# A change to a kernel

A Trainium2 kernel in raw Bass. Each change is traced through the code before it is run; then its result is given, and at the end why.

## The inputs

From the reference program:

~~~python
kernel_name = 'mk_flamingo_gated_d1_seqx_r4_c52ec3'
~~~

The reference program's inputs, by name, type and shape:

~~~text
x: float32 [32, 128, 256]
ctx_1024: float32 [32, 128, 256]
g_xattn: float32 [1]
g_ffn: float32 [1]
L0_xattn_wq_w: float32 [256, 256]
L0_xattn_wq_b: float32 [256]
L0_xattn_wk_w: float32 [256, 256]
L0_xattn_wk_b: float32 [256]
L0_xattn_wv_w: float32 [256, 256]
L0_xattn_wv_b: float32 [256]
L0_xattn_fo_w: float32 [256, 256]
L0_xattn_fo_b: float32 [256]
L0_ffn_weight: float32 [256, 256]
~~~

## The kernel

This version passes the check below. Parts that the changes do not touch are left out, as marked.

~~~python
from contextlib import ExitStack
import concourse.bass as bass
from concourse import mybir
F32 = mybir.dt.float32
F32R = mybir.dt.float32r
ALU = mybir.AluOpType
ACT = mybir.ActivationFunctionType
AX_X = mybir.AxisListType.X
P = 128
HEADS = 16
GROUP = 4
# ... lines 12 to 21 stand in the diff
    HD = D // HEADS
    KC = D // P
    NT = B
    NG = NT // GROUP
    N = GROUP * L
    SQ = 4
    R = N // 8
    HV = HD + 1
    assert L == P and D == KC * P and HD == 16 and HEADS == 16 and NT % GROUP == 0 and R == 64
    STEPS = NT + LAG["ffn"]
    with ExitStack() as es:
        def sb(name, shape, dt=F32):
            return es.enter_context(nc.sbuf_tensor(name, shape, dt))
        def ps(name):
            return es.enter_context(nc.psum_tensor(name, [P, 512], F32))
        def sem(name):
            return es.enter_context(nc.semaphore(name))
# ... lines 39 to 45 stand in the diff
        x1_t = sb("x1_t", [P, 2, 2, KC * L], F32R)
        nat = sb("nat", [P, 6, N])
        q_z = sb("q_z", [P, 2, 2, HEADS, R])
        k_z = sb("k_z", [P, 2, GROUP, HEADS, R])
        v_z = sb("v_z", [P, 2, GROUP, HV, R])
        shifted = sb("shifted", [P, 2, 256])
        probs_t = sb("probs_t", [P, 2, 16, 2, HEADS])
        row_max = sb("row_max", [P, 16])
        recip = sb("recip", [P, 16])
        attn = sb("attn", [P, 256])
        attn_t = sb("attn_t", [P, 2, HEADS, R])
        attn_in = sb("attn_in", [P, 2, KC, N])
        stats = sb("stats", [P, 4, 6])
        mv = sb("mv", [P, 4, 2])
        ln_c = sb("ln_c", [P, 4, 3])
        neg_half = sb("neg_half", [P, 1])
        ident = sb("ident", [P, P])
        ones_f = sb("ones_f", [P, P])
        in_class = sb("in_class", [P, 8])
        is_low = sb("is_low", [P, 1])
        half_bias = sb("half_bias", [P, 2])
        wq_t = sb("wq_t", [P, 2, KC, D], F32R)
        wk_t = sb("wk_t", [P, 2, KC, D], F32R)
        wv_t = sb("wv_t", [P, 2, KC, D], F32R)
        wo_t = sb("wo_t", [P, KC * D])
        wf_t = sb("wf_t", [P, KC * D], F32R)
        bo_row = sb("bo_row", [P, D])
        bo_gated = sb("bo_gated", [P, D])
        bias_col = sb("bias_col", [P, 3 * KC])
        gates = sb("gates", [P, 2])
        gates_t = sb("gates_t", [P, 2])
        scal = sb("scal", [P, 8])
        p_tr = ps("p_tr")
        p_proj = [ps("p_proj0"), ps("p_proj1")]
        p_score = ps("p_score")
        p_tx = ps("p_tx")
        p_value = ps("p_value")
        p_out = ps("p_out")
        p_ffn = ps("p_ffn")
        p_turn, p_x1t = p_tx[:, 0:256], p_tx[:, 256:512]
        w_loaded = sems("w_loaded", 5)
# ... lines 87 to 93 stand in the diff
        k_stacked = sems("k_stacked", 2)
        v_stacked = sems("v_stacked", 2)
# ... lines 96 to 102 stand in the diff
        wo_ordered = sem("wo_ordered")
        w_transposed = sem("w_transposed")
        w_hi = sem("w_hi")
        abs_summed = sem("abs_summed")
        abs_total = sem("abs_total")
        setup_chain = sem("setup_chain")
        w_ready = sem("w_ready")
        gates_tanh = sem("gates_tanh")
        bo_ready = sem("bo_ready")
        stats1 = sem("stats1")
        mv1 = sem("mv1")
        stats2 = sem("stats2")
        mv2 = sem("mv2")
        ln1_chain = sem("ln1_chain")
        ln2_chain = sem("ln2_chain")
        xn_ready = sem("xn_ready")
        x1n_ready = sem("x1n_ready")
        bias_added = sem("bias_added")
        xc_turned = sem("xc_turned")
        xc_hi = sem("xc_hi")
        xc_lo = sem("xc_lo")
# ... lines 124 to 129 left out
        exp_done = sem("exp_done")
# ... lines 131 to 134 left out
        out_done = sem("out_done")
        x1_ready = sem("x1_ready")
        x1_turned = sem("x1_turned")
        x1_hi = sem("x1_hi")
        x1_lo = sem("x1_lo")
        ffn_done = sem("ffn_done")
        y_ready = sem("y_ready")
        weights = [wq, wk, wv, wo, wf]
        w_raw = [attn_t[:, i // 2, 8 * (i % 2):8 * (i % 2) + 8, :].rearrange("p i r -> p (i r)").rearrange(
# ... lines 144 to 151 stand in the diff
            if dram is attn_dram:
                return dram[g:g + 1, :, :].rearrange("a p m -> (a p m)")
            n = NT // 2 // NG
            return dram[n * g:n * g + n, :, :, :].rearrange("a m p r -> (a m p r)")
        def chunk_rows(dram, g, c):
            return scratch(dram, g).rearrange("(k c p r) -> c p k r", k=8, c=KC, r=R)[c, :, :, :]
        def class_rows(dram, g, first, n):
            return scratch(dram, g).rearrange("(n f) -> n f", n=P)[first:first + n, :]
        def at(s, stage):
            n = s - LAG[stage]
            return n if 0 <= n < NT else None
        def begun(s, stage):
            return max(0, min(NT, s - LAG[stage] + 1))
        block = es.enter_context(nc.Block())
        @block.sync
        def _(sp):
            def load_x(t):
# ... lines 169 to 180 stand in the diff
                for i, b in enumerate((bq, bk, bv)):
                    for c in range(KC):
                        if i < 2:
                            col = b.rearrange("(i c d a) -> c d i a", c=KC, i=HEADS, a=1)[c, :, :, :]
                        else:
                            col = b[c * P:c * P + P].rearrange("(p a) -> p a", a=1)
                        sp.dma_start(bias_col[:, KC * i + c:KC * i + c + 1], col,
                                     allow_slow_non_contiguous=True).then_inc(bias_loaded, 16)
            def load_gates():
                sp.dma_start(bo_row[:, :], bo.rearrange("(a d) -> a d", a=1).to_broadcast([P, D])
                             ).then_inc(gates_loaded, 16)
                for i, g in enumerate((g_xattn, g_ffn)):
                    sp.dma_start(gates[:, i:i + 1],
                                 g.rearrange("(a d) -> a d", a=1).to_broadcast([P, 1])).then_inc(gates_loaded, 16)
            def read_q(g):
                sp.wait_ge(nat_written[0], 32 * (g + 1))
                if g >= 2:
                    sp.wait_ge(scored, GROUP * (g - 1))
                else:
                    sp.wait_ge(q_zeroed, g + 1)
                for a in range(2):
                    sp.dma_start(q_z[64 * a:64 * a + 64, g % 2, a, :, :].rearrange("p i r -> p (i r)"),
                                 class_rows(q_dram, g, 64 * a, 64)).then_inc(q_stacked[g % 2], 16)
            def read_k(g):
                sp.wait_ge(nat_written[1], 32 * (g + 1))
# ... lines 206 to 212 stand in the diff
                        sp.dma_start(k_z[h:h + 16, g % 2, b, :, :].rearrange("p i r -> p (i r)"),
                                     class_rows(k_dram, g, h, 16)).then_inc(k_stacked[g % 2], 16)
            def read_v(g):
                sp.wait_ge(nat_written[2], 32 * (g + 1))
                if g >= 2:
                    sp.wait_ge(value_done, GROUP * (g - 1))
                else:
                    sp.wait_ge(v_zeroed, 6 * (g + 1))
                for b in range(GROUP):
                    sp.dma_start(v_z[32 * b:32 * b + 32, g % 2, b, 0:HD, :].rearrange("p d r -> p (d r)"),
                                 class_rows(v_dram, g, 32 * b, 32)).then_inc(v_stacked[g % 2], 16)
            def write_attn(g):
                sp.wait_ge(attn_turned, GROUP * (g + 1))
                sp.dma_start(attn_dram[g, :, :], attn_t[:, g % 2, :, :].rearrange("p i r -> p (i r)")
                             ).then_inc(attn_written, 16)
            def read_attn(g):
                sp.wait_ge(attn_written, 16 * (g + 1))
                if g >= 2:
                    sp.wait_ge(out_done, GROUP * (g - 1))
                for c in range(KC):
                    sp.dma_start(attn_in[:, g % 2, c, :].rearrange("p (k r) -> p k r", r=R),
                                 chunk_rows(attn_dram, g, c)).then_inc(attn_loaded[g % 2], 16)
            def store(f):
# ... lines 236 to 261 stand in the diff
            load_weight(0)
            load_x(1)
            load_x(2)
            load_c(2)
            load_x(3)
            load_c(3)
            load_biases()
            for s in range(STEPS + 1):
                step(s)
            for i in range(4):
                sp.wait_ge(y_stored[i], 16 * (NT // 4))
        @block.gpsimd
        def _(pool):
            pool.memset(ident[:, :], 0.0).then_inc(const_ready, 1)
# ... lines 276 to 278 left out
            pool.affine_select(out=ident[:, :], in_=ident[:, :], compare_op=ALU.not_equal, fill=1.0, base=0,
# ... lines 280 to 286 left out
            def layer_norm(chain, src, dst, slot, t):
                c = ln_c[:, slot, :]
                nc.gpsimd.tensor_scalar(c[:, 0:1], mv[:, slot, 1:2], LN_EPS, None, ALU.add).then_inc(chain, 1)
# ... lines 290 to 292 left out
                nc.gpsimd.tensor_scalar(c[:, 2:3], mv[:, slot, 0:1], c[:, 1:2], -1.0, ALU.mult, ALU.mult
                                        ).then_inc(chain, 1)
                pool.wait_ge(chain, 3 * t + 3)
                return nc.gpsimd.tensor_scalar(dst, src, c[:, 1:2], c[:, 2:3], ALU.mult, ALU.add)
            def add_bias(o):
                if o == 0:
                    pool.wait_ge(bo_ready, 1)
                pool.wait_ge(xn_ready, o + 1)
                nc.gpsimd.tensor_tensor(x_all[:, o % SLOTS, :], x_all[:, o % SLOTS, :], bo_gated[:, :], ALU.add
                                        ).then_inc(bias_added, 1)
            def step(s):
                t = at(s, "ln1")
                if t is not None:
                    pool.wait_ge(mv1, t + 1)
                    pool.wait_ge(x_loaded[t % 8], 16 * (t // 8 + 1))
                    if t >= 2:
                        pool.wait_ge(xc_turned, t - 1)
                    layer_norm(ln1_chain, x_all[:, t % SLOTS, :], xn[:, t % 2, :], t % 2, t).then_inc(xn_ready, 1)
                o = at(s, "out")
                if o is not None:
                    pool.wait_ge(mv2, o + 1)
                    pool.wait_ge(x1_ready, o + 1)
                    if o >= 2:
                        pool.wait_ge(x1_turned, o - 1)
                    layer_norm(ln2_chain, x_all[:, o % SLOTS, :], x1n[:, o % 2, :], 2 + o % 2, o).then_inc(x1n_ready, 1)
                o = s + 2 - LAG["out"]
# ... lines 319 to 325 stand in the diff
        def _(act):
            def load_c(t):
                act.dma_start(c_in[:, t, :], ctx[t, :, :]).then_inc(c_loaded[t], 16)
            def load_weight(i):
                act.dma_start(w_raw[i], weights[i].rearrange("(c p) d -> p c d", p=P)).then_inc(w_loaded[i], 16)
# ... lines 331 to 337 stand in the diff
                src = w_bank[i][:, :]
                to = w[:, 0, :, :].rearrange("p c d -> p (c d)")
                if i < 2:
                    src = head_minor(src)
                    to = to.rearrange("p (c d i) -> p c d i", c=KC, i=HEADS)
                act.activation(to, src, ACT.Copy, scale=scale).then_inc(w_hi, 1)
            def weights_of():
                act.wait_ge(w_transposed, 4)
                act.activation(wo_t[:, :], w_bank[3][:, :], ACT.Copy).then_inc(w_hi, 1)
                act.wait_ge(gates_loaded, 48)
                act.activation(gates_t[:, :], gates[:, :], ACT.Tanh).then_inc(gates_tanh, 1)
                act.wait_ge(w_loaded[4], 16)
                act.activation(shifted[:, :, :].rearrange("p s q -> p (s q)"),
                               w_raw[4].rearrange("p c d -> p (c d)"), ACT.Abs,
                               accum_out=scal[:, 0:1]).then_inc(abs_summed, 1)
# ... lines 353 to 356 left out
            def keep_chunk(g, c):
                i = 6 * g + c
                act.wait_ge(projected, i + 1)
                if i == 0:
                    act.wait_ge(dve_const, 2)
                    act.wait_ge(bias_loaded, 16 * 3 * KC)
                if g > 0:
                    act.wait_ge(nat_written[c // KC], 32 * g)
                src, to = p_proj[i % 2][:, :], nat[:, c, :]
                if c < 2 * KC:
                    src = src.rearrange("p (q h y) -> p h q y", q=SQ, h=8)
                    to = to.rearrange("p (h q y) -> p h q y", q=SQ, h=8)
                else:
                    src = src.rearrange("p (w h y) -> p h w y", w=8, h=8)
                    to = to.rearrange("p (h w y) -> p h w y", w=8, h=8)
                act.activation(to, src, ACT.Identity, bias=bias_col[:, c:c + 1]).then_inc(nat_ready, 1)
                write_chunk(g, c)
            def step(s):
                t = at(s, "turn")
                if t is not None:
                    g = t // GROUP
                    act.wait_ge(xc_turned, t + 1)
# ... lines 379 to 388 stand in the diff
                    if e == 0:
                        act.wait_ge(dve_const, 4)
                        act.wait_ge(w_ready, 3 * KC + 1)
                    if e >= 2:
                        act.wait_ge(value_done, e - 1)
                    for half in range(2):
# ... lines 395 to 420 stand in the diff
        def _(dve):
            def fill_v(slot, half):
                dve.memset(v_z[:, slot, 2 * half:2 * half + 2, :, :], 0.0).then_inc(v_zeroed, 1)
            def ones_v(slot):
# ... lines 425 to 434 stand in the diff
                        src = src.rearrange("p (i d) -> p d i", i=HEADS)
                        hi, lo = (v.rearrange("p (d i) -> p d i", i=HEADS) for v in (hi, lo))
                    dve.scalar_tensor_tensor(out=lo, in0=src, scalar=scale, in1=hi.bitcast(F32),
                                             op0=ALU.mult, op1=ALU.subtract).then_inc(w_ready, 1)
            def small_constants():
                dve.wait_ge(bias_loaded, 16 * 3 * KC)
                dve.tensor_scalar(bias_col[:, 0:KC], bias_col[:, 0:KC], q_scale, None, ALU.mult).then_inc(dve_const, 1)
                dve.wait_ge(const_ready, 6)
                dve.tensor_reduce(is_low[:, :], in_class[:, :].rearrange("p (b s) -> p s b", s=2)[:, 1:2, :], AX_X,
                                  ALU.add).then_inc(setup_chain, 1)
                dve.wait_ge(setup_chain, 1)
                dve.tensor_scalar(half_bias[:, 0:1], is_low[:, :], MASKED, None, ALU.mult).then_inc(dve_const, 1)
                dve.tensor_scalar(half_bias[:, 1:2], is_low[:, :], -1.0, -MASKED, ALU.add, ALU.mult
                                  ).then_inc(dve_const, 1)
            def order_wo():
                dve.wait_ge(w_loaded[3], 16)
                dve.tensor_copy(wo_raw.rearrange("p c (d i) -> p c d i", i=HEADS),
                                w_raw[3].rearrange("p c (i d) -> p c d i", i=HEADS)).then_inc(wo_ordered, 1)
            def ternary_weights():
                dve.wait_ge(gates_tanh, 1)
# ... lines 455 to 461 stand in the diff
                dve.tensor_scalar(scal[:, 3:4], scal[:, 1:2], -0.5, None, ALU.mult).then_inc(setup_chain, 1)
                dve.tensor_tensor(scal[:, 4:5], scal[:, 1:2], gates_t[:, 1:2], ALU.mult).then_inc(setup_chain, 1)
                dve.wait_ge(setup_chain, 5)
                dve.wait_ge(w_transposed, 5)
                above, below = (probs_t[:, i, :, :, :].rearrange("p k x i -> p (k x i)") for i in range(2))
                dve.tensor_scalar(above, w_bank[4][:, :], scal[:, 2:3], None, ALU.is_gt).then_inc(setup_chain, 1)
                dve.tensor_scalar(below, w_bank[4][:, :], scal[:, 3:4], None, ALU.is_lt).then_inc(setup_chain, 1)
# ... lines 469 to 479 stand in the diff
                    dve.wait_ge(scored, e + 1)
                    dve.tensor_reduce(row_max[:, :], scores, AX_X, ALU.max).then_inc(max_done, 1)
                    dve.wait_ge(max_done, e + 1)
                    if e >= 2:
                        dve.wait_ge(probs_turned, e - 1)
# ... lines 485 to 524 stand in the diff
                    dve.wait_ge(value_done, v + 1)
                    dve.reciprocal(recip[:, :].rearrange("p (k a) -> p k a", a=1), out3[:, :, HD:HV]
                                   ).then_inc(recip_done, 1)
                    dve.wait_ge(recip_done, v + 1)
                    dve.tensor_tensor(attn[:, :].rearrange("p (k d) -> p k d", d=HD), out3[:, :, 0:HD],
                                      recip[:, :].rearrange("p (k a) -> p k a", a=1).to_broadcast([P, 16, HD]),
                                      ALU.mult).then_inc(attn_kept, 1)
                    g = v // GROUP
                    dve.wait_ge(attn_kept, v + 1)
                    if v == 0:
                        dve.wait_ge(w_transposed, 5)
                    if g >= 2:
# ... lines 537 to 556 stand in the diff
            for s in range(STEPS + 1):
                step(s)
        @block.tensor
        def _(pe):
            def turn_weight(i):
                pe.wait_ge(w_loaded[i], 16)
                if i == 3:
                    pe.wait_ge(wo_ordered, 1)
                w = wo_raw if i == 3 else w_raw[i]
                for kc in range(KC):
                    for oc in range(KC):
                        o = kc * D + oc * P
                        last = pe.transpose(w_bank[i][:, o:o + P], w[:, oc, kc * P:kc * P + P], ident[:, :])
                last.then_inc(w_transposed, 1)
            def scores(e):
                g, u = e // GROUP, e % GROUP
                if u == 0:
# ... lines 574 to 580 stand in the diff
                for s2 in range(2):
                    for sl in range(2):
                        for sq in range(SQ):
                            r = 16 * sq + 8 * sl + 4 * s2 + u
                            last = pe.matmul(cols[32 * sq:32 * sq + 32, s2, sl, :, :],
                                             q_z[:, g % 2, :, :, :].rearrange("p a i r -> p (a i) r")[:, :, r],
                                             k_z[:, g % 2, :, :, :].rearrange("p b i r -> p (b i) r")[:, :, r],
                                             start=True, stop=True)
                last.then_inc(scored, 1)
            def turn_probs(s, e):
                pe.wait_ge(shift_done, e + 1)
# ... lines 592 to 600 stand in the diff
            def values(v):
                g, u = v // GROUP, v % GROUP
                if u == 0:
                    pe.wait_ge(v_stacked[g % 2], 16 * GROUP * (g // 2 + 1))
                pe.wait_ge(exp_done, 2 * (v + 1))
# ... lines 606 to 612 stand in the diff
                        for sq in range(SQ):
                            r = 16 * sq + 8 * a + 4 * s2 + u
                            last = pe.matmul(cells[32 * sq:32 * sq + 32, s2, a, :, :],
                                             probs_t[:, v % 2, 8 * s2 + 2 * sq + a, :, :].rearrange("p x i -> p (x i)"),
                                             v_z[:, g % 2, :, :, :].rearrange("p b d r -> p (b d) r")[:, :, r],
                                             start=True, stop=True)
                last.then_inc(value_done, 1)
            PARTS = ((0, 0), (0, 1), (1, 0))
            def project(g, c):
# ... lines 622 to 629 stand in the diff
                    pe.wait_ge(nat_ready, i - 1)
                w, src = ((wq_t, 0), (wk_t, KC), (wv_t, KC))[c // KC]
                o = c % KC * P
                for kc in range(KC):
                    for ws, ms in PARTS:
                        last = pe.matmul(p_proj[i % 2][:, :], w[:, ws, kc, o:o + P], xc_t[:, g % 2, ms, src + kc, :],
                                         start=(kc == 0 and (ws, ms) == PARTS[0]),
                                         stop=(kc == KC - 1 and (ws, ms) == PARTS[-1]))
                last.then_inc(projected, 1)
            def step(s):
# ... lines 640 to 657 stand in the diff
                    if f >= 1:
                        pe.wait_ge(y_ready, f)
                    for kc in range(KC):
                        for part in range(2):
                            last = pe.matmul(p_ffn[:, 0:D], x1_t[:, f % 2, part, kc * L:(kc + 1) * L],
# ... lines 663 to 708 stand in the diff
        "L0_xattn_wv_w", "L0_xattn_wv_b", "L0_xattn_fo_w", "L0_xattn_fo_b", "L0_ffn_weight"]
def kernel(**inputs):
    import concourse.bacc as _bacc
    import numpy as _np
    from concourse.bass_utils import run_bass_kernel_spmd as _run
    nc = _bacc.Bacc("TRN2", target_bir_lowering=False, num_devices=1)
# ... lines 715 to 729 left out
~~~

## The check

Each version is built for the chip and then run in the instruction-level simulator with its race detector on. The run must end, and the outputs must be finite and agree with the reference within bounds. A version can fail by a data race, a semaphore race, a deadlock, NaN or inf, wrong values, a read of memory that it has not written, or a refusal by the build. The simulator fills memory that was never written with NaN and refuses most reads of bytes that still belong to an earlier tile. The race detector takes semaphore waits and drains, with what follows from them, as order. Queue order serves between TensorE's matmuls and transposes, except in the row-tile case below; on another engine it does not order a compute instruction's write after an earlier compute instruction's read, whatever the distance. It also counts as data races, when nothing orders them, two engines on one PSUM bank and 32-partition quadrant, reads included; two matmuls from different row tiles of one tiling mode into one bank and quadrant; and two Pool instructions in which different Q7 cores both read or both write the same 16 partitions, the cores being counted from each operand's start partition. A wait on an engine's compute instruction covers its earlier compute instructions. Most reads of SBUF or PSUM bytes last written under another tensor's name are refused, padding included.

## Change 1, to the kernel above

~~~diff
--- before.py
+++ after.py
@@ -12,10 +12,11 @@
 MASKED = -1e30
 LN_EPS = 1e-5
 TERNARY_EPS = 1e-5
-LAG = dict(ln1=0, turn=1, project=5, score=9, value=10, out=15, x1t=16, ffn=17)
-CHUNKS = ((0, 1), (2,), (3, 4), (5,))
+LAG = dict(ln1=0, turn=1, project=5, score=13, value=14, out=19, x1t=20, ffn=20)
+CHUNKS = ((0, 1), (2, 3), (4,), (5,))
 AHEAD = 4
-SLOTS = 24
+C_AHEAD = 2
+SLOTS = 26
 def gated_block(nc, x, ctx, g_xattn, g_ffn, wq, bq, wk, bk, wv, bv, wo, bo, wf, out, q_dram, k_dram, v_dram,
                 attn_dram):
     B, L, D = x.shape
@@ -39,7 +40,7 @@
         def sems(name, n):
             return [sem(f"{name}{i}") for i in range(n)]
         x_all = sb("x_all", [P, SLOTS, D])
-        c_in = sb("c_in", [P, 6, D])
+        c_in = sb("c_in", [P, 4, D])
         xn = sb("xn", [P, 2, D])
         x1n = sb("x1n", [P, 2, D])
         xc_t = sb("xc_t", [P, 2, 2, 2 * KC, N], F32R)
@@ -87,7 +88,7 @@
         bias_loaded = sem("bias_loaded")
         gates_loaded = sem("gates_loaded")
         x_loaded = sems("x_loaded", 8)
-        c_loaded = sems("c_loaded", 6)
+        c_loaded = sems("c_loaded", 4)
         y_stored = sems("y_stored", 4)
         nat_written = [sem("q_written"), sem("k_written"), sem("v_written")]
         q_stacked = sems("q_stacked", 2)
@@ -96,7 +97,7 @@
         attn_written = sem("attn_written")
         attn_loaded = sems("attn_loaded", 2)
         q_zeroed = sem("q_zeroed")
-        k_zeroed = sem("k_zeroed")
+        k_zeroed = sems("k_zeroed", 2)
         v_zeroed = sem("v_zeroed")
         const_ready = sem("const_ready")
         dve_const = sem("dve_const")
@@ -144,8 +145,10 @@
             "p (c d) -> p c d", c=KC) for i in range(4)]
         w_raw.append(attn_in[:, 0, 0, :].rearrange("p (c d) -> p c d", c=KC))
         wo_raw = attn_in[:, 0, 1, :].rearrange("p (c d) -> p c d", c=KC)
-        w_bank = [p_proj[0], p_proj[1], p_score, p_value, p_ffn]
+        w_bank = [p_value, p_out, p_ffn, p_tx, p_value]
         q_scale = float(HD) ** -0.5
+        def tr_bank(t):
+            return p_score if t in (1, 3) else p_tr
         def head_minor(w):
             return w.rearrange("p (c i d) -> p c d i", c=KC, i=HEADS)
         def scratch(dram, g):
@@ -169,12 +172,12 @@
                 if t >= 8:
                     sp.wait_ge(xn_ready, t - 7)
                 if t >= SLOTS:
-                    sp.wait_ge(y_stored[t % 4], 16 * ((t - SLOTS) // 4 + 1))
+                    sp.wait_ge(y_stored[(t - SLOTS) % 4], 16 * ((t - SLOTS) // 4 + 1))
                 sp.dma_start(x_all[:, t % SLOTS, :], x[t, :, :]).then_inc(x_loaded[t % 8], 16)
             def load_c(t):
-                if t >= 6:
-                    sp.wait_ge(xc_turned, t - 5)
-                sp.dma_start(c_in[:, t % 6, :], ctx[t, :, :]).then_inc(c_loaded[t % 6], 16)
+                if t >= 4:
+                    sp.wait_ge(xc_turned, t - 3)
+                sp.dma_start(c_in[:, t % 4, :], ctx[t, :, :]).then_inc(c_loaded[t % 4], 16)
             def load_weight(i):
                 sp.dma_start(w_raw[i], weights[i].rearrange("(c p) d -> p c d", p=P)).then_inc(w_loaded[i], 16)
             def load_biases():
@@ -206,7 +209,7 @@
                 if g >= 2:
                     sp.wait_ge(scored, GROUP * (g - 1))
                 else:
-                    sp.wait_ge(k_zeroed, 2 * (g + 1))
+                    sp.wait_ge(k_zeroed[g], 2)
                 for b in range(GROUP):
                     for a in range(2):
                         h = 64 * a + 16 * b
@@ -236,26 +239,26 @@
                 sp.wait_ge(y_ready, f + 1)
                 sp.dma_start(out[f, :, :], x_all[:, f % SLOTS, :]).then_inc(y_stored[f % 4], 16)
             def step(s):
-                n = s - LAG["project"]
                 a = s - LAG["value"]
-                if n >= GROUP and n % GROUP == 0 and n // GROUP <= NG:
-                    read_v(n // GROUP - 1)
                 if a >= GROUP and a % GROUP == 0 and a // GROUP <= NG:
                     read_attn(a // GROUP - 1)
                 if AHEAD <= s + AHEAD < NT:
                     load_x(s + AHEAD)
-                    load_c(s + AHEAD)
-                if s == 0:
+                if AHEAD <= s + C_AHEAD < NT:
+                    load_c(s + C_AHEAD)
+                if s == 1:
                     load_gates()
                     load_weight(3)
                     load_weight(4)
                 f = at(s - 1, "ffn")
                 if f is not None:
                     store(f)
-                if n >= 0 and n % GROUP == 1 and n // GROUP < NG:
+                n = s - LAG["project"]
+                if n >= 0 and n % GROUP == 3 and n // GROUP < NG:
                     read_q(n // GROUP)
-                if n >= 0 and n % GROUP == 3 and n // GROUP < NG:
                     read_k(n // GROUP)
+                if n >= GROUP and n % GROUP == 0 and n // GROUP <= NG:
+                    read_v(n // GROUP - 1)
                 if 0 <= a < NT and a % GROUP == GROUP - 1:
                     write_attn(a // GROUP)
             load_x(0)
@@ -319,7 +322,11 @@
                 if 0 <= o < NT:
                     add_bias(o)
                 if s == LAG["project"] + 1:
+                    pool.memset(k_z[:, 0, 2:4, :, :], 0.0).then_inc(k_zeroed[0], 1)
+                if s == LAG["project"] + 3:
                     pool.memset(q_z[:, 1, :, :, :], 0.0).then_inc(q_zeroed, 1)
+                if s == LAG["project"] + 5:
+                    pool.memset(k_z[:, 1, 0:2, :, :], 0.0).then_inc(k_zeroed[1], 1)
             for s in range(STEPS):
                 step(s)
         @block.scalar
@@ -331,7 +338,7 @@
             def fill_k(slot, half):
                 act.activation(k_z[:, slot, 2 * half:2 * half + 2, :, :].rearrange("p b i r -> p (b i r)"),
                                ones_f[:, 0:1].to_broadcast([P, 2 * HEADS * R]), ACT.Copy, scale=0.0
-                               ).then_inc(k_zeroed, 1)
+                               ).then_inc(k_zeroed[slot], 1)
             def weight_hi(i):
                 w, scale = ((wq_t, q_scale), (wk_t, 1.0), (wv_t, 1.0))[i]
                 act.wait_ge(w_transposed, i + 1)
@@ -379,10 +386,23 @@
                     if g >= 2:
                         act.wait_ge(projected, 6 * (g - 1))
                     o = t % GROUP * L
-                    act.activation(xc_t[:, g % 2, 0, :, o:o + L], p_tr[:, :].rearrange("p (b l) -> p b l", b=2 * KC),
+                    act.activation(xc_t[:, g % 2, 0, :, o:o + L], tr_bank(t)[:, :].rearrange("p (b l) -> p b l", b=2 * KC),
                                    ACT.Copy).then_inc(xc_hi, 1)
-                if 1 <= s <= 3:
-                    weight_hi(s - 1)
+                if s == 1:
+                    weight_hi(0)
+                if s == 4:
+                    weight_hi(1)
+                    weight_hi(2)
+                o = at(s, "x1t")
+                if o is not None:
+                    act.wait_ge(x1_turned, o + 1)
+                    if o >= 2:
+                        act.wait_ge(ffn_done, o - 1)
+                    act.activation(x1_t[:, o % 2, 0, :], p_x1t, ACT.Copy).then_inc(x1_hi, 1)
+                n = at(s, "project")
+                chunks = () if n is None else CHUNKS[n % GROUP]
+                for c in chunks[:1]:
+                    keep_chunk(n // GROUP, c)
                 e = at(s, "score")
                 if e is not None:
                     act.wait_ge(probs_turned, e + 1)
@@ -395,26 +415,18 @@
                         act.activation(probs_t[:, e % 2, :, half, :],
                                        p_turn.rearrange("p (k i) -> p k i", i=HEADS), ACT.Exp,
                                        bias=half_bias[:, half:half + 1]).then_inc(exp_done, 1)
-                n = at(s, "project")
-                for c in () if n is None else CHUNKS[n % GROUP]:
+                for c in chunks[1:]:
                     keep_chunk(n // GROUP, c)
-                o = at(s, "x1t")
-                if o is not None:
-                    act.wait_ge(x1_turned, o + 1)
-                    if o >= 2:
-                        act.wait_ge(ffn_done, o - 1)
-                    act.activation(x1_t[:, o % 2, 0, :], p_x1t, ACT.Copy).then_inc(x1_hi, 1)
-                if s == LAG["project"]:
+                if s == 7:
                     weights_of()
-                if s in (4, 8):
-                    fill_k(1, s // 4 - 1)
+                if s == 11:
+                    fill_k(1, 1)
             load_c(0)
             load_weight(1)
             load_c(1)
             load_weight(2)
             act.wait_ge(dve_const, 1)
             fill_k(0, 0)
-            fill_k(0, 1)
             for s in range(STEPS):
                 step(s)
         @block.vector
@@ -425,10 +437,10 @@
                 dve.wait_ge(v_zeroed, 6 * slot + 2)
                 for b in range(GROUP):
                     dve.memset(v_z[32 * b:32 * b + 32, slot, b, HD, :], 1.0).then_inc(v_zeroed, 1)
-            def weight_lo(i):
+            def weight_lo(i, chunks):
                 w, scale = ((wq_t, q_scale), (wk_t, 1.0), (wv_t, 1.0))[i]
                 dve.wait_ge(w_hi, i + 1)
-                for kc in range(KC):
+                for kc in chunks:
                     src = w_bank[i][:, kc * D:kc * D + D]
                     hi, lo = w[:, 0, kc, :], w[:, 1, kc, :]
                     if i < 2:
@@ -455,7 +467,7 @@
                 dve.wait_ge(gates_loaded, 48)
                 dve.tensor_scalar(bo_gated[:, :], bo_row[:, :], gates_t[:, 0:1], None, ALU.mult).then_inc(bo_ready, 1)
                 dve.wait_ge(abs_total, 1)
-                dve.tensor_scalar(scal[:, 1:2], p_turn[:, 0:1], 1.0 / (D * D), TERNARY_EPS, ALU.mult, ALU.max
+                dve.tensor_scalar(scal[:, 1:2], p_out[:, 0:1], 1.0 / (D * D), TERNARY_EPS, ALU.mult, ALU.max
                                   ).then_inc(setup_chain, 1)
                 dve.wait_ge(setup_chain, 2)
                 dve.tensor_scalar(scal[:, 2:3], scal[:, 1:2], 0.5, None, ALU.mult).then_inc(setup_chain, 1)
@@ -469,11 +481,19 @@
                 dve.wait_ge(setup_chain, 7)
                 dve.tensor_tensor(wf_t[:, :], above, below, ALU.subtract).then_inc(w_ready, 1)
             def step(s):
-                x1 = at(s - 1, "x1t")
-                if x1 is not None:
-                    dve.wait_ge(x1_hi, x1 + 1)
-                    dve.tensor_tensor(x1_t[:, x1 % 2, 1, :], p_x1t, x1_t[:, x1 % 2, 0, :].bitcast(F32),
-                                      ALU.subtract).then_inc(x1_lo, 1)
+                f = at(s - 1, "ffn")
+                if f is not None:
+                    dve.wait_ge(ffn_done, f + 1)
+                    dve.scalar_tensor_tensor(out=x_all[:, f % SLOTS, :], in0=p_ffn[:, 0:D], scalar=scal[:, 4:5],
+                                             in1=x_all[:, f % SLOTS, :], op0=ALU.mult, op1=ALU.add).then_inc(y_ready, 1)
+                t = at(s, "ln1")
+                if t is not None:
+                    dve.wait_ge(x_loaded[t % 8], 16 * (t // 8 + 1))
+                    if t >= 2:
+                        dve.wait_ge(xn_ready, t - 1)
+                    dve.bn_stats(stats[:, t % 2, :], x_all[:, t % SLOTS, :]).then_inc(stats1, 1)
+                    dve.wait_ge(stats1, t + 1)
+                    dve.bn_aggr(mv[:, t % 2, :], stats[:, t % 2, :]).then_inc(mv1, 1)
                 e = at(s, "score")
                 if e is not None:
                     scores = p_score[:, 0:256].rearrange("p (k j) -> p k j", j=HEADS)
@@ -485,40 +505,6 @@
                     dve.tensor_tensor(shifted[:, e % 2, :].rearrange("p (k j) -> p k j", j=HEADS), scores,
                                       row_max[:, :].rearrange("p (k a) -> p k a", a=1).to_broadcast([P, 16, HEADS]),
                                       ALU.subtract).then_inc(shift_done, 1)
-                t = at(s, "ln1")
-                if t is not None:
-                    dve.wait_ge(x_loaded[t % 8], 16 * (t // 8 + 1))
-                    if t >= 2:
-                        dve.wait_ge(xn_ready, t - 1)
-                    dve.bn_stats(stats[:, t % 2, :], x_all[:, t % SLOTS, :]).then_inc(stats1, 1)
-                    dve.wait_ge(stats1, t + 1)
-                    dve.bn_aggr(mv[:, t % 2, :], stats[:, t % 2, :]).then_inc(mv1, 1)
-                t = at(s, "turn")
-                if t is not None:
-                    o = t % GROUP * L
-                    g = t // GROUP
-                    dve.wait_ge(xc_hi, t + 1)
-                    dve.tensor_tensor(xc_t[:, g % 2, 1, :, o:o + L], p_tr[:, :].rearrange("p (b l) -> p b l", b=2 * KC),
-                                      xc_t[:, g % 2, 0, :, o:o + L].bitcast(F32), ALU.subtract).then_inc(xc_lo, 1)
-                f = at(s, "ffn")
-                if f is not None:
-                    dve.wait_ge(ffn_done, f + 1)
-                    dve.wait_ge(x1_ready, f + 1)
-                    dve.scalar_tensor_tensor(out=x_all[:, f % SLOTS, :], in0=p_ffn[:, 0:D], scalar=scal[:, 4:5],
-                                             in1=x_all[:, f % SLOTS, :], op0=ALU.mult, op1=ALU.add).then_inc(y_ready, 1)
-                o = at(s, "out")
-                if o is not None:
-                    dve.wait_ge(out_done, o + 1)
-                    dve.wait_ge(bias_added, o + 1)
-                    dve.scalar_tensor_tensor(out=x_all[:, o % SLOTS, :], in0=p_out[:, 0:D], scalar=gates_t[:, 0:1],
-                                             in1=x_all[:, o % SLOTS, :], op0=ALU.mult, op1=ALU.add).then_inc(x1_ready, 1)
-                if o is not None:
-                    dve.wait_ge(x1_ready, o + 1)
-                    if o >= 2:
-                        dve.wait_ge(x1n_ready, o - 1)
-                    dve.bn_stats(stats[:, 2 + o % 2, :], x_all[:, o % SLOTS, :]).then_inc(stats2, 1)
-                    dve.wait_ge(stats2, o + 1)
-                    dve.bn_aggr(mv[:, 2 + o % 2, :], stats[:, 2 + o % 2, :]).then_inc(mv2, 1)
                 v = at(s, "value")
                 if v is not None:
                     out3 = p_value[:, 0:16 * HV].rearrange("p (k d) -> p k d", d=HV)
@@ -537,20 +523,45 @@
                         dve.wait_ge(attn_written, 16 * (g - 1))
                     to = attn_t[:, g % 2, :, :].rearrange("p i (b l z u) -> p u z b l i", b=GROUP, l=2, z=2)
                     dve.transpose(to[:, v % GROUP, :, :, :, :], attn[:, :]).then_inc(attn_turned, 1)
-                if 1 <= s <= 3:
-                    weight_lo(s - 1)
-                if s == 3:
+                t = at(s, "turn")
+                if t is not None:
+                    o = t % GROUP * L
+                    g = t // GROUP
+                    dve.wait_ge(xc_hi, t + 1)
+                    dve.tensor_tensor(xc_t[:, g % 2, 1, :, o:o + L], tr_bank(t)[:, :].rearrange("p (b l) -> p b l", b=2 * KC),
+                                      xc_t[:, g % 2, 0, :, o:o + L].bitcast(F32), ALU.subtract).then_inc(xc_lo, 1)
+                o = at(s, "x1t")
+                if o is not None:
+                    dve.wait_ge(x1_hi, o + 1)
+                    dve.tensor_tensor(x1_t[:, o % 2, 1, :], p_x1t, x1_t[:, o % 2, 0, :].bitcast(F32),
+                                      ALU.subtract).then_inc(x1_lo, 1)
+                o = at(s, "out")
+                if o is not None:
+                    dve.wait_ge(out_done, o + 1)
+                    dve.wait_ge(bias_added, o + 1)
+                    dve.scalar_tensor_tensor(out=x_all[:, o % SLOTS, :], in0=p_out[:, 0:D], scalar=gates_t[:, 0:1],
+                                             in1=x_all[:, o % SLOTS, :], op0=ALU.mult, op1=ALU.add).then_inc(x1_ready, 1)
+                    dve.wait_ge(x1_ready, o + 1)
+                    if o >= 2:
+                        dve.wait_ge(x1n_ready, o - 1)
+                    dve.bn_stats(stats[:, 2 + o % 2, :], x_all[:, o % SLOTS, :]).then_inc(stats2, 1)
+                    dve.wait_ge(stats2, o + 1)
+                    dve.bn_aggr(mv[:, 2 + o % 2, :], stats[:, 2 + o % 2, :]).then_inc(mv2, 1)
+                if s in (2, 3):
+                    weight_lo(0, (s - 2,))
+                if s == 4:
                     small_constants()
-                if s == 4:
+                if s in (5, 6):
+                    weight_lo(s - 4, range(KC))
+                if s == 6:
                     fill_v(0, 1)
                     ones_v(0)
-                if s == 5:
                     order_wo()
-                if s == 6:
+                if s == 8:
                     ternary_weights()
-                if s in (7, 8):
-                    fill_v(1, s - 7)
-                if s == 8:
+                if s in (9, 10):
+                    fill_v(1, s - 9)
+                if s == 10:
                     ones_v(1)
             dve.memset(ones_f[:, :], 1.0).then_inc(dve_const, 1)
             fill_v(0, 0)
@@ -574,7 +585,7 @@
                     pe.wait_ge(q_stacked[g % 2], 16 * 2 * (g // 2 + 1))
                     pe.wait_ge(k_stacked[g % 2], 16 * 8 * (g // 2 + 1))
                 if e == 0:
-                    pe.wait_ge(w_ready, 3 * KC)
+                    pe.wait_ge(xc_lo, 4)
                 else:
                     pe.wait_ge(shift_done, e)
                 cols = p_score[:, 0:256].rearrange("p (z b s j) -> p z s b j", z=2, b=GROUP, s=2)
@@ -592,9 +603,9 @@
                 if e >= 1:
                     pe.wait_ge(exp_done, 2 * e)
                 else:
-                    pe.wait_ge(w_ready, 3 * KC + 1)
-                if begun(s - 1, "x1t") > 0:
-                    pe.wait_ge(x1_lo, begun(s - 1, "x1t"))
+                    pe.wait_ge(w_hi, 4)
+                if begun(s, "x1t") > 0:
+                    pe.wait_ge(x1_lo, begun(s, "x1t"))
                 for s2 in range(2):
                     last = pe.transpose(p_turn[:, P * s2:P * s2 + P], shifted[:, e % 2, P * s2:P * s2 + P], ident[:, :])
                 last.then_inc(probs_turned, 1)
@@ -606,7 +617,7 @@
                 if v >= 1:
                     pe.wait_ge(attn_kept, v)
                 else:
-                    pe.wait_ge(w_hi, 4)
+                    pe.wait_ge(w_ready, 3 * KC + 1)
                 cells = p_value[:, 0:16 * HV].rearrange("p (z b a d) -> p z a b d", z=2, b=GROUP, a=2)
                 for s2 in range(2):
                     for a in range(2):
@@ -622,8 +633,6 @@
                 i = 6 * g + c
                 if g == 0 and c % KC == 0:
                     pe.wait_ge(w_ready, c + KC)
-                if i < 2:
-                    pe.wait_ge(w_ready, 2 * KC)
                 if c == 0:
                     pe.wait_ge(xc_lo, GROUP * (g + 1))
                 if i >= 2:
@@ -640,18 +649,52 @@
                 e = at(s, "score")
                 if e is not None:
                     scores(e)
+                v = at(s, "value")
+                if v is not None:
+                    values(v)
                 t = at(s, "turn")
                 if t is not None:
                     if t == 0:
                         pe.wait_ge(const_ready, 4)
                     pe.wait_ge(xn_ready, t + 1)
-                    pe.wait_ge(c_loaded[t % 6], 16 * (t // 6 + 1))
-                    if t >= 1:
+                    pe.wait_ge(c_loaded[t % 4], 16 * (t // 4 + 1))
+                    if t >= 4:
                         pe.wait_ge(xc_lo, t)
+                    elif t >= 2:
+                        pe.wait_ge(xc_lo, t - 1)
                     for i in range(2 * KC):
-                        src = xn[:, t % 2, i * P:i * P + P] if i < KC else c_in[:, t % 6, (i - KC) * P:(i - KC) * P + P]
-                        last = pe.transpose(p_tr[:, i * L:(i + 1) * L], src, ident[:, :])
+                        src = xn[:, t % 2, i * P:i * P + P] if i < KC else c_in[:, t % 4, (i - KC) * P:(i - KC) * P + P]
+                        last = pe.transpose(tr_bank(t)[:, i * L:(i + 1) * L], src, ident[:, :])
                     last.then_inc(xc_turned, 1)
+                o = at(s, "x1t")
+                if o is not None:
+                    pe.wait_ge(x1n_ready, o + 1)
+                    if o >= 1:
+                        pe.wait_ge(x1_lo, o)
+                    if begun(s - 1, "score") > 0:
+                        pe.wait_ge(exp_done, 2 * begun(s - 1, "score"))
+                    for kc in range(KC):
+                        last = pe.transpose(p_x1t[:, kc * L:(kc + 1) * L], x1n[:, o % 2, kc * P:kc * P + P], ident[:, :])
+                    last.then_inc(x1_turned, 1)
+                o = at(s, "out")
+                if o is not None:
+                    g, q = o // GROUP, o % GROUP
+                    if q == 0:
+                        pe.wait_ge(attn_loaded[g % 2], 16 * KC * (g // 2 + 1))
+                    if o >= 1:
+                        pe.wait_ge(x1_ready, o)
+                    for kc in range(KC):
+                        last = pe.matmul(p_out[:, 0:D], attn_in[:, g % 2, kc, q * P:q * P + P],
+                                         wo_t[:, kc * D:(kc + 1) * D], start=(kc == 0), stop=(kc == KC - 1))
+                    last.then_inc(out_done, 1)
+                n = at(s, "project")
+                chunks = () if n is None else CHUNKS[n % GROUP]
+                for c in chunks[:1]:
+                    project(n // GROUP, c)
+                if e is not None:
+                    turn_probs(s, e)
+                for c in chunks[1:]:
+                    project(n // GROUP, c)
                 f = at(s, "ffn")
                 if f is not None:
                     pe.wait_ge(x1_lo, f + 1)
@@ -663,46 +706,20 @@
                                              wf_t[:, kc * D:(kc + 1) * D], start=(kc + part == 0),
                                              stop=(kc == KC - 1 and part == 1))
                     last.then_inc(ffn_done, 1)
-                o = at(s, "out")
-                if o is not None:
-                    g, b = o // GROUP, o % GROUP
-                    if b == 0:
-                        pe.wait_ge(attn_loaded[g % 2], 16 * KC * (g // 2 + 1))
-                    if o >= 1:
-                        pe.wait_ge(x1_ready, o)
-                    for kc in range(KC):
-                        last = pe.matmul(p_out[:, 0:D], attn_in[:, g % 2, kc, b * P:b * P + P], wo_t[:, kc * D:(kc + 1) * D],
-                                         start=(kc == 0), stop=(kc == KC - 1))
-                    last.then_inc(out_done, 1)
-                n = at(s, "project")
-                chunks = () if n is None else CHUNKS[n % GROUP]
-                for c in chunks[:1]:
-                    project(n // GROUP, c)
-                if e is not None:
-                    turn_probs(s, e)
-                v = at(s, "value")
-                if v is not None:
-                    values(v)
-                for c in chunks[1:]:
-                    project(n // GROUP, c)
-                o = at(s, "x1t")
-                if o is not None:
-                    pe.wait_ge(x1n_ready, o + 1)
-                    if o >= 1:
-                        pe.wait_ge(x1_lo, o)
-                    pe.wait_ge(exp_done, 2 * begun(s, "score"))
-                    for kc in range(KC):
-                        last = pe.transpose(p_x1t[:, kc * L:(kc + 1) * L], x1n[:, o % 2, kc * P:kc * P + P], ident[:, :])
-                    last.then_inc(x1_turned, 1)
-                if 1 <= s <= 3:
-                    turn_weight(s - 1)
-                if s == LAG["project"]:
+                if s == 1:
+                    turn_weight(0)
+                if s == 4:
+                    turn_weight(1)
+                    turn_weight(2)
+                if s == 7:
+                    pe.wait_ge(w_ready, 2)
                     turn_weight(3)
                     turn_weight(4)
-                if s == LAG["project"] + 1:
+                if s == 8:
                     pe.wait_ge(abs_summed, 1)
                     pe.wait_ge(dve_const, 1)
-                    pe.matmul(p_turn[:, 0:1], ones_f[:, :], scal[:, 0:1], start=True, stop=True).then_inc(abs_total, 1)
+                    pe.wait_ge(w_ready, 2 * KC)
+                    pe.matmul(p_out[:, 0:1], ones_f[:, :], scal[:, 0:1], start=True, stop=True).then_inc(abs_total, 1)
             for s in range(STEPS):
                 step(s)
 _INS = ["x", "ctx_1024", "g_xattn", "g_ffn", "L0_xattn_wq_w", "L0_xattn_wq_b", "L0_xattn_wk_w", "L0_xattn_wk_b",
~~~

### Trace

**Step 1. Inventory, in diff order.**
- `LAG`: score 13, value 14, out 19, x1t 20, ffn 20. `CHUNKS` is now (0,1),(2,3),(4),(5). `C_AHEAD=2`, `SLOTS=26`.
- `c_in` and `c_loaded` go 6→4. `k_zeroed` becomes two semaphores.
- `w_bank` = p_value, p_out, p_ffn, p_tx, p_value. `tr_bank(t)` is p_score for t=1,3, else p_tr.
- SP: `load_x` waits `y_stored[(t-SLOTS)%4]`; `load_c` waits `xc_turned, t-3`; q/k/v reads regrouped; gates and weights 3,4 at s=1.
- Pool: memsets of k_z slot 0 half 1 (s=6), q_z slot 1 (s=8), k_z slot 1 half 0 (s=10).
- ACT: x1t and first chunk before exp; weight_hi at s=1,4; weights_of at s=7; fill_k(1,1) at s=11.
- DVE: the `ffn` result one step later and first; ln1 before score; x1t at s; weight_lo split; the scale sum read from p_out.
- PE: values early, then turn, x1t, out, chunk, turn_probs, chunk, ffn; new waits for weights.

**Step 2. Space.** `x_all` grows 2·256·4 = 2048 B per partition and `c_in` shrinks by 2048 B. Semaphores fall by one. Nothing grows.

**Step 3. c_in ring.** `load_c(4)` at SP s=2 waits `xc_turned >= 1`, so slot 0 has been turned. `load_c(t)` runs at s=t-2 and needs turn t-4, which PE does at step t-3. PE waits `c_loaded[t % 4], 16*(t//4+1)`, and the next increment of that semaphore comes only after the turn that followed the wait. No two loads share a count in flight.

**Step 4. x_all ring.** Load 26 at SP s=22 waits `y_stored[0] >= 16`, meaning store 0. Store 0 is issued at s=21 (`at(s-1,"ffn")`), one step earlier. Store 4, on the same semaphore, is issued at s=25, behind that wait. The index `(t-SLOTS)%4` is needed since 26 is no multiple of 4, and it is present. In the tail, the final waits ask for all increments.

**Step 5. k_z zeroing.** k_zeroed[0] gets fill_k(0,0) and the Pool memset of halves 2:4 at s=6. k_zeroed[1] gets Pool at s=10 and fill_k(1,1) at ACT s=11. `wait_ge(k_zeroed[g], 2)` takes the full sum of each, so two incrementing engines leave no ambiguity. All four halves are covered. read_k(0) is at s=8 and read_k(1) at s=12. q_z slot 1 is zeroed at s=8, before read_q(1) at s=12.

**Step 6. Turn banks.** Turns 0 and 1 write p_tr and p_score with no wait. Turn 2 reuses p_tr after `xc_lo >= 1`. Turn 3 reuses p_score after `xc_lo >= 2`. Turn 4 waits 4. DVE's low part follows xc_hi, so ACT's read is covered too. Can scores(0) overwrite turn 3? It waits `xc_lo >= 4`, which closes it.

**Step 7. Weight banks.** p_value: weight 0 at PE s=1, ACT high at s=1, DVE low at s=2,3 (w_ready 1,2). PE s=7 waits `w_ready >= 2` before turn_weight(4) reuses it. p_out: weight 1 at s=4, low at DVE s=5 (w_ready 4); the ones matmul at s=8 waits `w_ready, 2*KC` = 4. p_ffn: weight 2, low at s=6 (w_ready 6). p_tx: weight 3 at s=7, read by ACT under w_hi 4; turn_probs(0) waits `w_hi >= 4`. values(0) waits `w_ready >= 7`, after DVE compared p_value. The wait also covers p_ffn for ffn(0). p_proj no longer holds weights, so dropping `if i < 2` loses nothing. Project c=0,2,4 wait 2,4,6, met by DVE at s=3,5,6, no later than the PE steps 5,6,7.

**Step 8. Setup liveness.** order_wo at DVE s=6 needs w_loaded[3], issued at SP s=1. PE s=7 turns weights 3 and 4; ACT s=7 produces wo_t, tanh and abs; PE s=8 sums; DVE s=8 reads p_out. bias constants are at DVE s=4, before keep_chunk(0) at s=5. v_zeroed counts: 1, then 2, 6 at s=6; 7 at s=9, then 8, 12 at s=10. read_v(0) is at s=9 and read_v(1) at s=13. `shifted` and probs_t, borrowed during setup, are free through abs_total and w_ready 7.

**Step 9. p_tx shared by p_turn and p_x1t.** Take s=20: PE x1t(0) waits exp_done 2·begun(19) = 14, so all exps through step 19 are done. ACT reads p_x1t, DVE waits x1_hi and reads it, and turn_probs(7) waits `x1_lo >= begun(20,"x1t")` = 1. Next, x1t(1) waits exp_done 16 and x1_lo 1. Does the new same-step wait deadlock? DVE reaches x1t after scored, value_done and xc_turned, all given by PE earlier in the step. ACT reaches x1t after its turn only, before exp. No cycle. In the tail the exp count saturates and x1_lo remains.

**Step 10. Moved values: WAR on attn.** PE values(v) now precedes turn_probs, so value_done no longer implies the current shift_done. What orders `attn` write v after transpose v-1's read? The reciprocal is issued after that transpose, and DVE waits `recip_done, v + 1` before the write; that wait covers earlier DVE instructions, tail included. `recip` itself is covered by PE's `attn_kept >= v`. row_max is covered by PE's `shift_done >= e` behind scored.

**Step 11. Removed x1_ready wait before y.** ffn_done f+1 follows x1_lo, x1_hi, x1_turned, x1n_ready, and Pool's waits on mv2 and x1_ready. The x_all write, the statistics read and Pool's read are all ordered before y. p_ffn reuse waits `y_ready >= f`, produced at DVE step f+20, first in the step. PE reaches ffn(f) last in that step.

**Step 12. SP ordering against PE.** read_q(g) at s=4g+8 waits scored 4(g-1), whose last score is at PE step 4g+8 and comes first. read_v(g) at s=4g+9 waits value_done 4(g-1), PE step 4g+9, after a score whose q/k reads are older. write_attn(g) at 4g+17 needs DVE step 4g+17; read_attn(g) at 4g+18 precedes out(4g) at 4g+19. At 4g+17, read_v(g+2) comes before write_attn(g) but needs only PE's values of the same step. Chunks 2,3 are kept at 4g+6 and chunk 5 at 4g+8, before their readers. Loads run ahead of these blocking waits.

**Step 13. Chunk order.** PE chunk 0, turn_probs, chunk 1; ACT keep 0, exp, keep 1. Project i waits `nat_ready, i-1`. For chunk 3 that is keep 1, made in the previous step; for chunk 2 it is keep 0. The p_proj alternation holds.

**Step 14. Pool and tail.** add_bias(o) at s=o+17 precedes DVE out at o+19; bo_ready comes at s=8. Pool's ln2 at o+19 waits x1_turned o-1, which PE makes at o+18. Last ffn is at s=NT+19, inside STEPS=NT+20; its y and store fall in the extra step of DVE and SP.

**Step 15. Weighing.** No fault was found. The riskiest new access is the PE write of p_turn beside p_x1t in one bank in the same step, closed by `pe.wait_ge(x1_lo, begun(s, "x1t"))`. Next is the attn overwrite, closed by the recip_done wait. The forecast is a pass, with residual risk in the long reordering.

Verdict before the run: it passes the check (chance of passing: 88 in 100).

### Result

The version passed the check. It also gave the right result on a Trainium2 chip.

## Why change 1 passed

A near version deadlocked:

~~~text
DeadlockException: Deadlock detected!
simulate(): machine quiescent with 7 timeline(s) still parked — deadlock:
  Core 0: SP waits for an instruction of its own.
  Core 0: SP is stuck at I-244 (DMACopy, kernel.py:176): y_stored2 (Sem121) is 0 and must be >= 16. SP I-255 (DMACopy, kernel.py:240) would add 16, but comes 6 instructions after this wait, on the same engine; 7 more instructions would add to it.
  Core 0: PE is stuck at I-3763 (EventSemaphore, just before kernel.py:667): c_loaded0 (Sem115) is 96 and must be >= 112. SP I-246 (DMACopy, kernel.py:180) would add 16, but comes 1 instruction after I-244, where SP is stuck; 1 more instruction would add to it.
[cut]
~~~

From that version to this one:

~~~diff
--- before.py
+++ after.py
@@ -173,5 +173,5 @@
                     sp.wait_ge(xn_ready, t - 7)
                 if t >= SLOTS:
-                    sp.wait_ge(y_stored[t % 4], 16 * ((t - SLOTS) // 4 + 1))
+                    sp.wait_ge(y_stored[(t - SLOTS) % 4], 16 * ((t - SLOTS) // 4 + 1))
                 sp.dma_start(x_all[:, t % SLOTS, :], x[t, :, :]).then_inc(x_loaded[t % 8], 16)
             def load_c(t):
~~~

`SLOTS` rises from 24 to 26, and in this kernel a reload of an `x_all` slot waits for the store of the block that used it, t - SLOTS. Stores signal `y_stored[f % 4]`. With 24, a multiple of 4, `t % 4` and `(t - SLOTS) % 4` are equal; with 26 they differ by 2. The changed line `sp.wait_ge(y_stored[(t - SLOTS) % 4], 16 * ((t - SLOTS) // 4 + 1))` keeps wait and store on the same semaphore.

Load 26 runs on SP at s=22 and asks for `y_stored[0]` at 16. That is store 0, issued at s=21, already behind it in the past. It also protects slot 0, which store 0 reads.

The near version asked for `y_stored[26 % 4]`, that is `y_stored2`, at 16. Store 2 is the first to signal that semaphore, and SP issues it at s=23, after the wait. The message says this: the increment "comes 6 instructions after this wait, on the same engine". `load_c(24)` follows in the same SP step, so `c_loaded0` stays at 96 while PE's turn 24 needs 16·(24//4+1) = 112.

The deciding rule comes from the code and the message: an engine cannot pass a wait whose only increments it issues later itself.

The trace in hindsight. The forecast was right. Step 4 decided it: it set load 26 at s=22 against store 0 at s=21 and said why 26 needs the new index, the near version's fault exactly.

Step 12 is false in "Loads run ahead of these blocking waits": in SP's `step`, `read_attn(a // GROUP - 1)` stands before `load_x(s + AHEAD)`, so its waits on `attn_written` and `out_done` block the loads of that step. They are met by earlier steps' work.

Step 15 ranked the `p_turn`/`p_x1t` bank and the `attn` overwrite as riskiest. The pass leaves both closed in the simulator; a version without either wait is not run.

To carry over. When a ring's slot count changes, recheck each wait that picks a semaphore by `t % n` for the ring's previous user: if the count is no longer a multiple of n, the index must come from the previous user, and its store must be issued before the wait on that queue.
